# A change to a kernel

A Trainium2 kernel in raw Bass. Each change is traced through the code before it is run; then its result is given, and at the end why.

## The kernel

This version passes the check below. Parts that the changes do not touch are left out, as marked.

~~~python
from contextlib import ExitStack
from itertools import islice
import numpy as np
import concourse.bass as bass
import concourse.mybir as mybir
F32 = mybir.dt.float32
F32R = mybir.dt.float32r
BF16 = mybir.dt.bfloat16
ALU = mybir.AluOpType
ACT = mybir.ActivationFunctionType
AX = mybir.AxisListType
ds = bass.ds
P = 128
BATCH = 64
# ... lines 15 to 18 left out
GROUPS = BATCH // GT
# ... lines 20 to 24 left out
    def __init__(self, sem, credit=0):
        self.sem, self.credit, self.base = sem, credit, credit
# ... lines 27 to 30 left out
class Claim:
    def __init__(self, sem, base, credit, total):
        self.sem, self.base, self.credit, self.total = sem, base, credit, total
    def at(self, n):
        return n + self.base
    def free(self, n):
        return n + 1 + (self.base - self.credit)
def for_groups(eng, body, peel=1):
# ... lines 39 to 41 left out
    for left in range(2 * peel - 1, -1, -1):
        body(GROUPS - 1 - left, 1 - left % 2, left)
def three_passes(eng, out, lhs, rhs, start=True, stop=True):
    eng.matmul(out, lhs[0], rhs[0], start=start, stop=False)
    eng.matmul(out, lhs[0], rhs[1], start=False, stop=False)
    return eng.matmul(out, lhs[1], rhs[0], start=False, stop=stop)
# ... lines 48 to 82 left out
    def claim(self, name, total, credit=0, owner=None):
# ... lines 84 to 90 left out
        for who, sem, credit in self.credits:
# ... lines 92 to 95 left out
        self.claim, self.n = claim, 0
# ... lines 97 to 123 left out
    def pool(self, eng, g, par=0):
# ... lines 125 to 228 left out
class TailLayerNorm(LayerNorm):
    def __init__(self, core, tail, bias=None, dest=None, once=False):
        self.core, self.batch, self.bias, self.once = core, tail, bias, once
# ... lines 232 to 256 left out
class TailRanges:
    SUMMED = BATCH - GT
    def __init__(self, core, added, place):
        self.core, self.added = core, added
        cl, G, cut = core.claim, GROUPS - 1, place
# ... lines 262 to 282 left out
    def scalar(self, eng, t):
        known = isinstance(t, int)
        if not known or 1 <= t <= self.SUMMED:
            eng.wait_ge(self.added.sem, self.added.at(t))
# ... lines 287 to 289 left out
        if not known or t >= GT:
# ... lines 291 to 294 left out
    def extremes(self, eng, g):
        b = ds(GT * g, GT)
        eng.wait_ge(self.added.sem, self.added.at(GT * g + GT))
# ... lines 298 to 317 left out
    def vector(self, eng, t):
        k = t % GT
        eng.wait_ge(self.added.sem, self.added.at(t + 1))
# ... lines 321 to 347 left out
class Setup(Phase):
# ... lines 349 to 388 left out
        eng.affine_select(out=c.ident[:, :], in_=c.ident[:, :], compare_op=ALU.not_equal, fill=1.0,
                          base=0, pattern=[[-1, P]], channel_multiplier=1)\
# ... lines 391 to 394 left out
        eng.memset(c.eps[:, :], EPS).then_inc(self.const_ready.sem, 1)
        eng.wait_ge(self.const_ready.sem, self.const_ready.at(5))
    def tensor(self, eng):
        c = self.core
        eng.wait_ge(self.const_ready.sem, self.const_ready.at(3))
        self.attention.fold_tensor(eng)
        for n in range(self.BANKS):
            for q in range(4):
                if 16 * q in self.cols(n) or n == 0 == q:
                    eng.wait_ge(self.ctx_loaded[q].sem, self.ctx_loaded[q].at(16))
            if n >= self.RING:
                eng.wait_ge(self.lo_done.sem, self.lo_done.at(n - self.RING + 1))
            for j, b in enumerate(self.cols(n)):
                mm = eng.transpose(c.bank(n % self.RING)[0:CDIM, j * KEYS:(j + 1) * KEYS],
                                   self.rows[:, b, :], c.ident[0:KEYS, 0:KEYS])
            mm.then_inc(self.ctx_turned.sem, 1)
    def scalar(self, eng):
        c = self.core
        self.attention.fold_scalar(eng)
        for n in range(self.BANKS):
            w = len(self.cols(n)) * KEYS
            s = slice(self.PER * n * KEYS, self.PER * n * KEYS + w)
            eng.wait_ge(self.ctx_turned.sem, self.ctx_turned.at(n + 1))
            eng.activation(c.ct_hi[:, s], c.bank(n % self.RING)[0:CDIM, 0:w], ACT.Copy)\
               .then_inc(self.hi_done.sem, 1)
    def vector(self, eng):
        c = self.core
        self.attention.fold_vector(eng)
        for n in range(self.BANKS):
            w = len(self.cols(n)) * KEYS
            s = slice(self.PER * n * KEYS, self.PER * n * KEYS + w)
            eng.wait_ge(self.hi_done.sem, self.hi_done.at(n + 1))
            eng.tensor_tensor(c.ct_lo[:, s], c.bank(n % self.RING)[0:CDIM, 0:w], c.ct_hi[:, s].bitcast(F32),
                              ALU.subtract).then_inc(self.lo_done.sem, 1)
        eng.wait_ge(self.const_ready.sem, self.const_ready.at(5))
        eng.wait_ge(self.lo_done.sem, self.lo_done.at(self.BANKS))
        eng.sem_inc(self.done.sem, 1)
class CrossAttention(Phase):
    WIN = 8
    WINDOWS = BATCH // WIN
    KBLOCK = P // WIN
    BLOCKS = -(-KEYS // KBLOCK)
# ... lines 437 to 445 stand in the diff
        H = heads
        self.rows = H * KEYS
        self.chunks = -(-self.rows // P)
        self.full = self.rows // P
        self.uses = -(-self.chunks // GT)
        self.banks = [6, 6, 4] if H == 16 else [4, 4]
        self.NB = len(self.banks)
        self.pairs = H // 2
        self.quads = H // 4
        self.vuses = self.BLOCKS * self.quads
        self.units = self.vuses // 2
        self.rounds = self.units // self.STAGES
        self.key_plan = (4, 3, 2, 5, 4, 5, 2, 7) if H == 16 else (2, 2, 1, 2, 2, 2, 2, 3)
        self.val_plan = (3, 4, 4, 2, 3, 2, 2, 0) if H == 16 else (2, 1, 2, 1, 2, 2, 0, 0)
        self.plan = self.make_plan()
        self.tail = self.make_plan(last=True)
        self.first = self.vuses + H + self.key_plan[-1]
        self.per_window = 2 * H + self.vuses
        self.gcyc = GT * self.uses + 1
        sb, ctx = core.sb, ExitStack()
        self.scope = ctx
        n = lambda s: f"{name}_{s}"
        self.mt_hi = sb(ctx, n("mt_hi"), [CDIM, H, P], F32R)
        self.mt_lo = sb(ctx, n("mt_lo"), [CDIM, H, P], F32R)
        self.vo_hi = sb(ctx, n("vo_hi"), [CDIM, H, P], F32R)
        self.vo_lo = sb(ctx, n("vo_lo"), [CDIM, H, P], F32R)
        self.bias = sb(ctx, n("bias"), [P, P], F32)
        if self.affine:
            self.gb = sb(ctx, n("gamma_beta"), [P, 2], F32)
        if self.masked:
            self.mask_u8 = sb(ctx, n("mask_u8"), [P, KEYS], mybir.dt.uint8)
            self.mask_add = sb(ctx, n("mask_add"), [P, self.banks[0], KEYS], F32R)
            self.ident_r = sb(ctx, n("ident_r"), [P, P], F32R)
            self.some_key = sb(ctx, n("some_key"), [P, 2], F32)
        self.zt = sb(ctx, n("zt"), [P, 2, GT * P], F32)
        self.e = sb(ctx, n("e"), [P, 2, self.rows], F32)
        self.pt = sb(ctx, n("pt"), [P, self.chunks, P], F32)
        self.val = sb(ctx, n("val"), [P, 2, self.chunks, P], F32)
        self.mx = sb(ctx, n("mx"), [P, H], F32)
        self.sm = sb(ctx, n("sm"), [P, H], F32)
        self.rs = sb(ctx, n("rs"), [P, H], F32)
        with ExitStack() as prep:
# ... lines 488 to 492 left out
            if setup:
                setup.attention = self
                setup.rows = sb(prep, "ctx_rows", [KEYS, BATCH, CDIM], F32)
        self.keys = sb(ctx, n("keys"), [P, 2, GT, H, KEYS], F32)
        self.ctw = [sb(ctx, n("window" + h), [CDIM, KEYS * self.WIN], F32R) for h in ("hi", "lo")]
        self.std2 = sb(ctx, n("std2"), [P, BATCH], F32) if tail and self.setup else None
        self.stage_scope = ExitStack()
        self.stage = sb(self.stage_scope, n("stage"), [P, self.STAGES, self.PART * P], F32)
        if not tail:
# ... lines 502 to 517 left out
        self.ln = TailLayerNorm(core, known, self.bias) if known else LayerNorm(core, twice, self.bias)
        self.next_stats = TailStats(core, self.std2) if tail else None
# ... lines 520 to 552 left out
                for _ in range(self.val_plan[i]):
                    mine.append(("v", v, place))
                    v, place = v + 1, place + 1
            plan.append(mine)
        return plan
    def plan_of(self, i, last):
        return (self.tail if last else self.plan)[i]
    def use(self, w, place):
        return self.first + w * self.per_window + place
    def key_group(self, i):
        return 1 + (i + 1) // GT
    def keys_use(self, w, par, b, last):
        head = sum(self.head_span(b)) - 1
        for i in range(3) if par == 0 else range(3, 7):
            for kind, h, place in self.plan_of(i, last):
                if kind == "k" and h == head:
                    return self.use(w, place)
        return self.use(w - 1, next(place for kind, h, place in self.plan[-1] if kind == "k" and h == head))
    def value_use(self, w, v):
        if w == 0:
            return v
        return self.use(w - 1, next(place for mine in self.plan for kind, n, place in mine
                                    if kind == "v" and n == v))
    def value_rows(self, v):
        block = v // self.quads
        return self.WIN * min(self.KBLOCK, KEYS - self.KBLOCK * block)
    def t_use(self, w, i, j, last):
        par, k = i // GT, i % GT
        n = 1 + 2 * self.gcyc * w + self.gcyc * par + self.uses * k + j
        return n + (1 if k >= 2 and not (last and par == 1) else 0)
    def t_slot(self, i, j, last):
        return self.t_use(0, i, j, last) % 2
    def z_use(self, w, par):
        return 1 + 2 * self.gcyc * w + self.gcyc * par + 2 * self.uses
    def load_weights(self, eng):
        s, w, pairs = self.src, self.heads * HEAD // 2, self.pairs // 2
        for n in range(2):
            sem, cols = self.w_half[n].sem, slice(w * n, w * n + w)
            for dst, src in ((self.wq, s["wq"]), (self.wk, s["wk"]), (self.wv, s["wv"])):
                eng.dma_start(dst[:, cols], src[:, cols]).then_inc(sem, 16)
            eng.dma_start(self.wo[:, pairs * n:pairs * n + pairs, :], s["wo"][cols].rearrange("(p r) d -> r p d", r=P))\
               .then_inc(sem, 16)
# ... lines 595 to 602 stand in the diff
            if self.affine:
                eng.dma_start(self.gb[:, 0:1], s["gamma"].unsqueeze(1)).then_inc(sem, 16)
# ... lines 605 to 611 stand in the diff
            self.setup.load_x(eng)
        if self.next_stats and not self.setup:
            self.after.load(eng)
        if self.left:
            self.quant.load(eng)
        for u in range(self.units):
            self.store_values(eng, 0, u)
        self.load_values(eng, 0)
        self.load_values(eng, 1)
        for t in range(BATCH - 2):
            w, i = t // self.WIN, t % self.WIN
            if w + 1 < self.WINDOWS:
                for kind, v, _ in self.plan[i]:
                    if kind == "v" and v % 2 == 1:
                        self.store_values(eng, w + 1, v // 2)
            self.load_values(eng, t + 2)
            if self.next_stats and self.setup and t + 2 == self.WIN * (self.WINDOWS - 1):
                self.after.load(eng)
    def store_values(self, eng, w, u):
        block, part = u * 2 // self.quads, (u * 2 % self.quads) // 2
        slot, n = u % self.STAGES, self.value_rows(2 * u)
        eng.wait_ge(self.proj_copied.sem, self.proj_copied.at(self.value_use(w, 2 * u + 1) + 1))
        dst = self.v_dram[w, self.PART * part:self.PART * (part + 1), P * block:P * block + n, :]
        eng.dma_start(dst.rearrange("h r d -> r h d"),
                      self.stage[0:n, slot, :].rearrange("r (h d) -> r h d", d=P))\
           .then_inc(self.stored[slot].sem, 16)
    def load_values(self, eng, t):
        w, i = t // self.WIN, t % self.WIN
        if i == 0:
            for s in range(self.STAGES):
                eng.wait_ge(self.stored[s].sem, self.stored[s].at(16 * self.rounds * (w + 1)))
        if t >= 2:
            eng.wait_ge(self.sum_done.sem, self.sum_done.at(t - 1))
        src = self.v_dram[w].rearrange("h (k b) d -> (h k) b d", b=self.WIN)[:, i, :]
        n, sem = P * self.full, self.val_in[t % 2].sem
        eng.dma_start(self.val[:, t % 2, 0:self.full, :],
                      src[0:n].rearrange("(i p) d -> p i d", p=P)).then_inc(sem, 16)
        eng.dma_start(self.val[0:self.rows - n, t % 2, self.full, :], src[n:self.rows]).then_inc(sem, 16)
    def products_bank(self, p, s):
        return (self.core.ps_s if p % 2 == 0 else self.core.ps_p)[0:CDIM, s, :]
    def project_keys(self, eng, bank, g, h):
        c, cols = self.core, ds(GCOLS * g, GCOLS)
# ... lines 654 to 671 left out
    def turn_z(self, eng, g, u, slot):
        c = self.core
        eng.wait_ge(self.ln.z_ready.sem, self.ln.z_ready.at(GT * g + GT))
        eng.wait_ge(self.t_copied.sem, self.t_copied.free(u))
# ... lines 676 to 678 left out
    def turn_chunks(self, eng, j, src, use, slot):
        c = self.core
        eng.wait_ge(self.t_copied.sem, self.t_copied.free(use))
        for i in range(GT * j, min(GT * j + GT, self.chunks)):
            w = min(P, self.rows - P * i)
            mm = eng.transpose(c.ps_t[0:w, slot, (i % GT) * P:(i % GT + 1) * P],
                               src[:, P * i:P * i + w], c.ident[:, :])
        mm.then_inc(self.t_done.sem, 1)
    def scores(self, eng, t, b, zt, keys, first=False):
        c = self.core
        h0, nh = self.head_span(b)
        if not first:
            eng.wait_ge(self.shifted.sem, self.shifted.at(self.NB * (t - 1) + b + 1))
        o = c.ps_s[:, b, 0:nh * KEYS]
        mm = eng.matmul(o, zt, keys[:, h0:h0 + nh, :], start=True, stop=not self.masked)
        if self.masked:
            mask = self.mask_add[:, 0:nh, :].rearrange("p h k -> p (h k)")
            mm = eng.matmul(o, self.ident_r[:, :], mask, start=False, stop=True)
        mm.then_inc(self.scores_ready.sem, 1)
    def weighted_sum(self, eng, w, i, last, chunks):
        c, t = self.core, self.WIN * w + i
        if 0 in chunks:
            eng.wait_ge(self.val_in[i % 2].sem, self.val_in[i % 2].at(32 * (self.WIN // 2 * w + i // 2 + 1)))
            eng.wait_ge(self.res_done.sem, self.res_done.at(t))
        for n in chunks:
            r = min(P, self.rows - P * n)
            if n % GT == 0:
                eng.wait_ge(self.t_copied.sem, self.t_copied.at(self.t_use(w, i, n // GT, last) + 1))
            mm = eng.matmul(c.ps_o[:, (i % 2) * P:(i % 2 + 1) * P], self.pt[0:r, n, :],
                            self.val[0:r, i % 2, n, :], start=(n == 0), stop=(n == self.chunks - 1))
        if self.chunks - 1 in chunks:
            mm.then_inc(self.sum_done.sem, 1)
    def fold_tensor(self, eng):
        c = self.core
        def turn_weights(p):
            cols = slice(P * p, P * p + P)
            if p % (self.pairs // 2) == 0:
                half = self.w_half[p // (self.pairs // 2)]
                eng.wait_ge(half.sem, half.at(16 * 4))
            if p >= 2:
                eng.wait_ge(self.wt_ready.sem, self.wt_ready.at(p - 1))
            o = c.ps_t[:, p % 2, :]
            eng.transpose(o[:, 0:P], self.wq[:, cols], c.ident[:, :])
            eng.transpose(o[:, P:P + CDIM], self.wk[:, cols], c.ident[0:CDIM, 0:CDIM])
            eng.transpose(o[:, P + CDIM:P + 2 * CDIM], self.wv[:, cols], c.ident[0:CDIM, 0:CDIM])\
# ... lines 724 to 729 stand in the diff
            for s in range(2):
                r = slice(HEAD * s, HEAD * s + HEAD)
                o = self.products_bank(p, s)
                eng.matmul(o[:, 0:P], wt[r, P:P + CDIM], wt[r, 0:P], start=True, stop=True)
                mm = eng.matmul(o[:, P:2 * P], wt[r, P + CDIM:P + 2 * CDIM], self.wo[r, p, :],
                                start=True, stop=True)
            mm.then_inc(self.prod_done.sem, 1)
        turn_weights(0)
        for p in range(self.pairs):
            if p + 1 < self.pairs:
                turn_weights(p + 1)
            products(p)
        eng.wait_ge(self.lo_done.sem, self.lo_done.at(4 * self.pairs))
# ... lines 743 to 751 stand in the diff
            if u < self.vuses:
                self.project_values(eng, c.bank(u % 5), 0, u)
            else:
                self.project_keys(eng, c.bank(u % 5), (u - self.vuses) // H, (u - self.vuses) % H)
        self.turn_z(eng, 0, 0, 0)
        eng.wait_ge(self.t_copied.sem, self.t_copied.at(1))
        eng.wait_ge(self.proj_copied.sem, self.proj_copied.at(self.first))
        if self.masked:
            eng.wait_ge(self.mask_ready.sem, self.mask_ready.at(5))
        for k in range(2):
            for b in range(self.NB):
                self.scores(eng, k, b, self.zt[:, 0, k * P:(k + 1) * P], self.keys[:, 0, k], first=k == 0)
        def window(w, last):
            for i in range(self.WIN):
                t, par, k, n2 = self.WIN * w + i, i // GT, i % GT, (i + 2) % GT
                ends = last and par == 1
                par2 = par if n2 == k + 2 else 1 - par
                plan = iter(self.plan_of(i, last))
                def project_next(n=1):
                    for what in islice(plan, n):
                        self.project(eng, w, i, what, last)
                eng.wait_ge(self.probs_ready.sem, self.probs_ready.at(t + 1))
                for j in range(self.uses):
                    self.turn_chunks(eng, j, self.e[:, k % 2, :], self.t_use(w, i, j, last),
                                     self.t_slot(i, j, last))
                    if j < self.uses - 1:
                        project_next()
                if not (ends and k >= 2):
                    if k == 2:
                        eng.wait_ge(self.t_copied.sem, self.t_copied.at(self.z_use(w, par) + 1))
                    for b in range(self.NB):
                        if k == 2:
                            eng.wait_ge(self.proj_copied.sem,
                                        self.proj_copied.at(self.keys_use(w, par, b, last) + 1))
                        self.scores(eng, t + 2, b, self.zt[:, par2, n2 * P:(n2 + 1) * P], self.keys[:, par2, n2])
                        project_next()
                if k == 1 and not ends:
                    u = self.z_use(w, par)
                    self.turn_z(eng, 2 * w + par + 1, u, self.z_use(0, par) % 2)
                for j in range(self.uses):
                    self.weighted_sum(eng, w, i, last, range(GT * j, min(GT * j + GT, self.chunks)))
                    project_next(self.WIN if j == self.uses - 1 else 1)
# ... lines 794 to 812 left out
            self.copy_keys(eng, u, bank, self.key_group(i) % 2, n)
        else:
            self.copy_values(eng, u, bank, w + 1, n)
    def copy_zt(self, eng, par, u, slot):
        c = self.core
        eng.wait_ge(self.t_done.sem, self.t_done.at(u + 1))
        if self.affine:
            eng.activation(self.zt[:, par, :], c.ps_t[:, slot, :], ACT.Identity,
                           scale=self.gb[:, 0:1], bias=self.gb[:, 1:2]).then_inc(self.t_copied.sem, 1)
        else:
            eng.activation(self.zt[:, par, :], c.ps_t[:, slot, :], ACT.Copy)\
               .then_inc(self.t_copied.sem, 1)
    def copy_chunks(self, eng, j, dst, use, slot):
        c = self.core
        i0, i1 = GT * j, min(GT * j + GT, self.chunks)
        full = min(i1, self.full)
        eng.wait_ge(self.t_done.sem, self.t_done.at(use + 1))
        src = c.ps_t[:, slot, :].rearrange("p (i d) -> p i d", i=GT)
        if full > i0:
            mm = eng.activation(dst[:, i0:full, :], src[:, 0:full - i0, :], ACT.Copy)
        if full < i1:
            w = self.rows - P * full
            mm = eng.activation(dst[0:w, full, :], src[0:w, full - i0, :], ACT.Copy)
        mm.then_inc(self.t_copied.sem, 1)
    def exponentials(self, eng, t, par):
        eng.wait_ge(self.shifted.sem, self.shifted.at(self.NB * (t + 1)))
        eng.activation(self.e[:, par, :], self.e[:, par, :], ACT.Exp).then_inc(self.exp_ready.sem, 1)
    def fold_scalar(self, eng):
        c = self.core
        for p in range(self.pairs + 1):
            if p < self.pairs:
                eng.wait_ge(self.w_turned.sem, self.w_turned.at(p + 1))
                if p >= 2:
                    eng.wait_ge(self.prod_done.sem, self.prod_done.at(p - 1))
                eng.activation(self.wt[:, p % 2, :], c.ps_t[:, p % 2, 0:P + 2 * CDIM], ACT.Copy)\
                   .then_inc(self.wt_ready.sem, 1)
            if p >= 1:
                eng.wait_ge(self.prod_done.sem, self.prod_done.at(p))
                for s in range(2):
                    for w in range(2):
                        eng.activation((self.mt_hi, self.vo_hi)[w][:, 2 * (p - 1) + s, :],
                                       self.products_bank(p - 1, s)[:, w * P:(w + 1) * P], ACT.Copy,
# ... lines 855 to 863 stand in the diff
        for u in range(self.first):
            if u < self.vuses:
                self.copy_values(eng, u, c.bank(u % 5), 0, u)
            else:
                self.copy_keys(eng, u, c.bank(u % 5), (u - self.vuses) // H, (u - self.vuses) % H)
        self.copy_zt(eng, 0, 0, 0)
        self.exponentials(eng, 0, 0)
        def window(w, last):
            for i in range(self.WIN):
                t, par, k = self.WIN * w + i, i // GT, i % GT
                ends = last and par == 1
                more = not (ends and k == GT - 1)
                plan = iter(self.plan_of(i, last))
                def copy_next(n):
                    for what in islice(plan, n):
                        self.copy_proj(eng, w, i, what)
                if more and H == 8:
                    self.exponentials(eng, t + 1, (k + 1) % 2)
                for j in range(self.uses):
                    self.copy_chunks(eng, j, self.pt, self.t_use(w, i, j, last), self.t_slot(i, j, last))
                    if j < self.uses - 1:
                        copy_next(1)
                if more and H > 8:
                    self.exponentials(eng, t + 1, (k + 1) % 2)
                copy_next(self.NB)
                if k == 1 and not ends:
                    self.copy_zt(eng, 1 - par, self.z_use(w, par), self.z_use(0, par) % 2)
                copy_next(self.WIN)
                if self.left:
                    self.left.scalar(eng, t)
        first = 0
        if self.left:
            window(0, False)
            first = 1
        with eng.Fori(first, self.WINDOWS - 1) as w:
            window(w, False)
        window(self.WINDOWS - 1, True)
    def shift(self, eng, t, par):
        c = self.core
        by_head = lambda a, nh: a.rearrange("p (h k) -> p h k", h=nh)
        source = []
        for b in range(self.NB):
# ... lines 906 to 945 left out
    def vector(self, eng):
# ... lines 947 to 962 left out
        if not self.setup:
            self.ln.vector_stats(eng, 0)
        if not self.setup:
            self.fold_vector(eng)
        if self.setup:
            self.setup.wait_x(eng)
# ... lines 969 to 971 left out
        if self.left:
            self.quant.quantise_weights(eng)
# ... lines 974 to 976 left out
        def body(g, par, left):
            last = left == 0
            for k in range(GT):
# ... lines 980 to 992 left out
                if self.next_stats and t > 0:
                    eng.wait_ge(self.res_done.sem, self.res_done.at(t))
                    self.next_stats.tile(eng, t - 1)
# ... lines 996 to 999 left out
                if self.next_stats and self.setup and last:
                    self.after.prepare(eng, k)
        if self.next_stats:
# ... lines 1003 to 1007 left out
        if self.next_stats:
            self.next_stats.tile(eng, BATCH - 1)
# ... lines 1010 to 1012 left out
    def gpsimd(self, eng):
        eng.wait_ge(self.before.sem, self.before.at(1))
        if self.next_stats and not self.setup:
# ... lines 1016 to 1020 left out
        if self.left:
            self.left.gpsimd(eng)
            self.quant.over_partitions(eng, 0)
        eng.wait_ge(self.proj_done.sem, self.proj_done.at(self.vuses))
        self.copy_window(eng, 1)
        if self.next_stats and not self.setup:
            self.after.split_weights(eng)
        v_last = max(place for mine in self.plan for kind, _, place in mine if kind == "v")
        def groups(w, more):
            for g in (2 * w + 1, 2 * w + 2):
                self.ln.pool(eng, g)
                self.ln.pool_bias(eng, g)
                if self.next_stats and g >= 2:
                    self.next_stats.pool(eng, g - 2)
# ... lines 1035 to 1039 left out
        if self.next_stats:
# ... lines 1041 to 1052 left out
        if self.next_stats:
            for g in range(GROUPS - 3, GROUPS):
                self.next_stats.pool(eng, g)
# ... lines 1056 to 1064 left out
class Hidden(Phase):
    RING = 4
    row_bias = False
    def setup(self, before, widths, func, ln):
        core = self.core
        self.before, self.widths, self.func = before, widths, func
# ... lines 1071 to 1081 left out
        self.added = cl("added", G, credit=2, owner="vector")
# ... lines 1083 to 1100 left out
    def hidden(self, eng, g, par, first=False):
# ... lines 1102 to 1114 left out
    def output(self, eng, g, par, tiles=range(GT)):
        if 0 in tiles:
            self.wait_hidden(eng, g)
            eng.wait_ge(self.added.sem, self.added.free(g))
# ... lines 1119 to 1148 left out
    def copy_zt(self, eng, g, par, first=False):
# ... lines 1150 to 1159 left out
    def activate(self, eng, g, par, first=False):
        eng.wait_ge(self.added.sem, self.added.free(g))
# ... lines 1162 to 1185 left out
    def apply_gates(self, eng, g, par, which=range(5)):
        pass
    def add_output(self, eng, g, par):
# ... lines 1189 to 1195 left out
        eng.tensor_tensor(xg, self.obank(par).rearrange("p (k d) -> p k d", k=GT), xg, ALU.add)\
           .then_inc(self.added.sem, 1)
# ... lines 1198 to 1200 left out
    def vector_walk(self, eng):
# ... lines 1202 to 1206 left out
        def step(g, par, left):
            if left > 1:
                self.ln.vector_z(eng, g + 2)
            if self.next_stats and g > 0:
                eng.wait_ge(self.added.sem, self.added.at(g))
                self.next_stats.moments(eng, g - 1)
# ... lines 1213 to 1222 left out
            if self.next_stats and g > 0:
                self.next_stats.aggregate(eng, g - 1)
            self.add_output(eng, g, par)
        if self.next_stats:
# ... lines 1227 to 1230 left out
        eng.wait_ge(self.added.sem, self.added.at(GROUPS))
        eng.sem_inc(self.done.sem, 1)
        if self.next_stats:
            self.next_stats.vector(eng, GROUPS - 1)
# ... lines 1235 to 1242 left out
class SiluFfn(Hidden):
# ... lines 1244 to 1246 left out
    def __init__(self, core, before, attention):
# ... lines 1248 to 1251 left out
        attention.after = self
# ... lines 1253 to 1268 left out
        self.setup(before, [P] * C, ACT.Silu, TailLayerNorm(core, attention.next_stats, once=True))
        self.next_stats = TailStats(core)
# ... lines 1271 to 1317 left out
    def gpsimd(self, eng):
        for g in range(GROUPS):
            self.next_stats.pool(eng, g)
# ... lines 1321 to 1334 left out
class QuantFfn(Phase):
# ... lines 1336 to 1338 left out
    def __init__(self, core, before, attention):
        self.core, self.before = core, before
# ... lines 1341 to 1344 left out
        n = lambda s: "f1_" + s
        self.h = sb(ctx, n("h"), [P, GROUPS, C, GT * P], F32)
        self.wt = sb(ctx, n("wt"), [P, 2, C, P], BF16)
        self.b1 = sb(ctx, n("b1"), [P, C], F32)
        self.row = core.tail_mv[:, :, :].rearrange("p b s -> p (b s)").rearrange("p (s b) -> p s b", s=2)
        self.zu2 = sb(ctx, n("zu"), [P, GT * P], F32)
        self.zqt0 = sb(ctx, n("zqt"), [P, GT * P], BF16)
        self.ones = core.tail_rstd[:, :].bitcast(BF16)
        self.bias_rows = sb(ctx, n("bias_rows"), [P, P], BF16)
        self.rng = sb(ctx, n("rng"), [P, 2, GROUPS], F32)
        small = core.stats[:, :, :].rearrange("p k s -> p (k s)")
        self.red, self.all = (core.tail_stats[:, k, :].rearrange("p (s w) -> p s w", s=3) for k in range(2))
        self.sc = small[:, 0:16].rearrange("p (s w) -> p s w", s=2)
        self.ws = core.rstd2[:, :].rearrange("p (s w) -> p s w", s=2)
        ctx.close()
        last = GROUPS - 1
        self.w = self.h[:, last, 0:2, :].rearrange("p w (c d) -> p w c d", c=C)
        self.wq = self.h[:, last, 2, :].bitcast(BF16).rearrange("p (w c d) -> p w c d", w=2, c=C)
        attention.quant = self
        self.left = attention.left = TailRanges(core, attention.res_done,
                                                lambda g, k, a, b: self.h[:, last - 1 - g, k, a:b])
        self.bias = self.row[:, :, :].rearrange("p s b -> p (s b)")
        cl, G = core.claim, GROUPS
        self.loaded = cl("quant_loaded", 16 * 3)
        self.chain = Chain(cl("quant_step", 90))
        self.reduce_ready = cl("reduce_ready", 2)
        self.reduced = cl("reduced", 2)
        self.x_extremes = cl("x_extremes", 2)
        self.turned_extremes = cl("turned_extremes", 2)
        self.wq_ready = cl("wq_ready", 1)
        self.wt_turned = cl("turned", 2)
        self.wt_ready = cl("wt_ready", 2)
        self.scale_ready = cl("scale_ready", 2)
        self.late_ready = cl("late_scales", 2)
        self.shifted = cl("z_ready", GT * G)
        self.rounded = cl("zq_step", G)
        self.zq_turned = cl("zt_turned", G)
        self.zqt_ready = cl("zt_copied", G)
        self.hid_done = cl("hid_done", C * G)
        self.act_done = cl("act_done", C * G)
        self.ranged = cl("ranged", 2 * G)
        self.h_shifted = cl("h_shifted", G)
# ... lines 1387 to 1392 stand in the diff
        self.out_done = cl("out_done", G)
        self.added = cl("added", G, credit=2, owner="vector")
        self.done = cl("phase_done", 1)
    def zu(self, par):
        return self.core.z[:, :, :].rearrange("p k d -> p (k d)") if par == 0 else self.zu2[:, :]
    def zqt(self, par):
        return self.zqt0[:, :] if par == 0 else self.h[:, GROUPS - 1, 3, 2 * P:4 * P].bitcast(BF16)
    def hq(self, g, par, first, half):
        if first:
            return self.zu(half).bitcast(BF16)
        return self.h[:, 0, 2 * par + half, :].bitcast(BF16)
    def load(self, eng):
        s, sem = self.src, self.loaded.sem
        with self.core.nc.allow_non_contiguous_dma("small columns"):
            eng.dma_start(self.w[:, 0], s["W1"].rearrange("(c p) d -> p c d", p=P)).then_inc(sem, 16)
            eng.dma_start(self.w[:, 1], s["W2"].rearrange("p (c h) -> p c h", c=self.C)).then_inc(sem, 16)
            eng.dma_start(self.b1[:, :], s["b1"].rearrange("(c p) -> p c", p=P)).then_inc(sem, 16)
    def sync(self, eng):
        s = self.src
        eng.wait_ge(self.before.sem, self.before.at(1))
        eng.wait_ge(self.bias_clear.sem, self.bias_clear.at(2))
        for row in self.SPLIT:
            eng.dma_start(self.bias[row:row + 1, :], s["b2"].unsqueeze(0)).then_inc(self.bias_loaded.sem, 16)
    def over_partitions(self, eng, n):
        eng.wait_ge(self.reduce_ready.sem, self.reduce_ready.at(n + 1))
        eng.partition_all_reduce(self.all[:, 2 * n, :], self.red[:, 2 * n, :], P,
                                 bass.bass_isa.ReduceOp.max).then_inc(self.reduced.sem, 1)
    def gpsimd(self, eng):
        eng.wait_ge(self.before.sem, self.before.at(1))
        eng.memset(self.ones[:, :], 1.0).then_inc(self.bias_clear.sem, 1)
        eng.wait_ge(self.hid_done.sem, self.hid_done.at(self.C * GROUPS))
        eng.memset(self.bias[:, :], 0.0).then_inc(self.bias_clear.sem, 1)
        self.over_partitions(eng, 1)
    def scales(self, eng, n):
        mx, neg_mn = self.all[:, 1 + n, 0:1], self.all[:, 1 + n, 1:2]
        sc = lambda j: self.sc[:, n, j:j + 1]
        do = lambda ins: self.chain.step(eng, ins)
        do(eng.tensor_tensor(sc(5), mx, neg_mn, ALU.add))
        do(eng.tensor_scalar(sc(0), sc(5), 1.0 / 255.0, 1e-8, ALU.mult, ALU.max))
        do(eng.reciprocal(sc(1), sc(0)))
        do(eng.tensor_tensor(sc(5), neg_mn, sc(1), ALU.mult))
        do(eng.tensor_scalar(sc(5), sc(5), MAGIC, MAGIC, ALU.add, ALU.subtract))
# ... lines 1435 to 1459 left out
    def vector(self, eng):
        c, C, left = self.core, self.C, self.left
# ... lines 1462 to 1497 left out
        for_groups(eng, step, peel=2)
# ... lines 1499 to 1518 left out
        def integers(g, par, first=False):
# ... lines 1520 to 1523 left out
            eng.tensor_scalar(self.hq(g, par, first, 1), h, self.sc[:, 1, 6:7], None, ALU.add)\
               .then_inc(self.high_ready.sem, 1)
# ... lines 1526 to 1528 left out
        def step(g, par, left):
# ... lines 1530 to 1535 left out
            eng.scalar_tensor_tensor(out=xg, in0=c.bank(7 - 3 * par), scalar=self.sc[:, 1, 4:5], in1=xg,
                                     op0=ALU.mult, op1=ALU.add).then_inc(self.added.sem, 1)
        for_groups(eng, step, peel=2)
        eng.wait_ge(self.added.sem, self.added.at(GROUPS))
        eng.sem_inc(self.done.sem, 1)
    def wait_place(self, eng, g):
        eng.wait_ge(self.low_ready.sem, self.low_ready.at(1))
        eng.wait_ge(self.high_ready.sem, self.high_ready.at(1))
        eng.wait_ge(self.out_done.sem, self.out_done.at(g - 1))
    def tensor(self, eng):
# ... lines 1546 to 1583 left out
        for_groups(eng, step, peel=2)
        eng.wait_ge(self.bias_ready.sem, self.bias_ready.at(1))
        def output(g, par, first=False):
            o = c.bank(7 - 3 * par)
            eng.wait_ge(self.added.sem, self.added.free(g))
            eng.matmul(o, self.ones[:, :], self.bias_rows[:, :].unsqueeze(1).broadcast_to([P, GT, P]), start=True, stop=False)
            eng.wait_ge(self.low_ready.sem, self.low_ready.at(g + 1))
            eng.wait_ge(self.high_ready.sem, self.high_ready.at(g + 1))
# ... lines 1592 to 1603 left out
    def scalar(self, eng):
# ... lines 1605 to 1644 left out
        for_groups(eng, step, peel=2)
# ... lines 1646 to 1650 left out
        def integers(g, par, first=False):
# ... lines 1652 to 1655 left out
            eng.activation(self.hq(g, par, first, 0), h, ACT.Identity, bias=self.sc[:, 1, 6:7])\
               .then_inc(self.low_ready.sem, 1)
# ... lines 1658 to 1667 left out
        for_groups(eng, step, peel=2)
# ... lines 1669 to 1699 left out
class GatedFfn(Hidden):
# ... lines 1701 to 1707 left out
    def __init__(self, core, before, attention):
# ... lines 1709 to 1714 left out
        self.attention, attention.after = attention, self
# ... lines 1716 to 1739 left out
        self.setup(before, [P] * 4 + [H], ACT.Gelu, TailLayerNorm(core, attention.next_stats))
        self.tail = TailStats(core)
# ... lines 1742 to 1771 left out
        i, sem = self.i, self.loaded.sem
# ... lines 1773 to 1783 left out
        i, sem = self.i, self.w2_loaded.sem
# ... lines 1785 to 1807 left out
    def gpsimd(self, eng):
# ... lines 1809 to 1812 left out
        for g in range(GROUPS):
            if g + self.AHEAD + 1 < GROUPS:
                self.make_z(eng, g + self.AHEAD + 1)
            self.tail.pool(eng, g)
# ... lines 1817 to 1832 left out
    def logits(self, eng, g):
        use = self.logit_use(g)
        eng.wait_ge(self.zt_copied.sem, self.zt_copied.at(g + 1))
        eng.wait_ge(self.ring_taken.sem, self.ring_taken.free(use))
# ... lines 1837 to 1851 left out
    def spread_gates(self, eng, g, j):
        use = self.gate_use(g, j)
        eng.wait_ge(self.rows_copied.sem, self.rows_copied.at(2 * g + 1))
        eng.wait_ge(self.ring_taken.sem, self.ring_taken.free(use))
# ... lines 1856 to 1922 left out
        eng.activation(score, score, ACT.Exp, scale=-1.0).then_inc(self.exp_ready.sem, 1)
# ... lines 1924 to 1988 left out
    def vector(self, eng):
# ... lines 1990 to 2014 left out
        for g in range(GROUPS):
# ... lines 2016 to 2034 left out
            eng.wait_ge(self.added.sem, self.added.at(g + 1))
            self.tail.vector(eng, g)
# ... lines 2037 to 2068 left out
class WideAttention(Phase):
    MEANS_BANK = 1
    def __init__(self, core, before, gated):
        self.core, self.before = core, before
# ... lines 2073 to 2086 left out
        self.ln = TailLayerNorm(core, gated.tail, self.bias)
        self.tail = TailStats(core)
# ... lines 2089 to 2099 left out
        self.added = cl("added", G, credit=2, owner="vector")
        self.done = cl("phase_done", 1)
    def gpsimd(self, eng):
# ... lines 2103 to 2107 left out
        with eng.Fori(0, GROUPS - 2) as g:
            self.ln.pool_bias(eng, g + 2)
            self.tail.pool(eng, g)
        self.tail.pool(eng, GROUPS - 2)
        self.tail.pool(eng, GROUPS - 1)
    def tensor(self, eng):
# ... lines 2114 to 2143 left out
        def means(g):
            self.tail.wait(eng, g)
            for k in range(GT):
                b = GT * g + k
                eng.matmul(c.bank(self.MEANS_BANK)[:, BANK - BATCH + b:BANK - BATCH + b + 1],
                           c.x[:, b, :], self.tail.rstd[:, b:b + 1], start=True, stop=True)
        prepare(0, 0, True)
        scores(0, 0, True)
        def step(g, par, left):
# ... lines 2153 to 2165 left out
            eng.wait_ge(self.added.sem, self.added.at(g))
# ... lines 2167 to 2221 left out
    def vector(self, eng):
# ... lines 2223 to 2229 left out
        def step(g, par, left):
# ... lines 2231 to 2238 left out
            eng.tensor_tensor(xg, c.bank(7), xg, ALU.add).then_inc(self.added.sem, 1)
            if left > 0:
                self.softmax_back(eng, g + 1, 1 - par)
            eng.wait_ge(self.added.sem, self.added.at(g + 1))
            self.tail.vector(eng, g)
        for g in range(GROUPS):
            step(g, g % 2, GROUPS - 1 - g)
        eng.wait_ge(self.added.sem, self.added.at(GROUPS))
        eng.sem_inc(self.done.sem, 1)
class RoutedFfn(Phase):
# ... lines 2249 to 2257 left out
    def __init__(self, core, before, wide):
        self.core, self.before = core, before
        self.wide, self.batch, wide.routed = wide, wide.tail, self
# ... lines 2261 to 2264 left out
        with ExitStack() as beside:
# ... lines 2266 to 2272 left out
            self.gamma = sb(beside, n("gamma"), [P, P], F32)
            self.beta = sb(beside, n("beta"), [P, P], F32)
# ... lines 2275 to 2329 left out
        self.y_ready = cl("added", G, credit=2, owner="vector")
# ... lines 2331 to 2376 left out
    def load(self, eng):
        i, sem = self.i, self.loaded.sem
# ... lines 2379 to 2383 left out
        ld(self.gamma[:, :], i["gamma"].partition_broadcast(P))
        ld(self.beta[:, :], i["beta"].partition_broadcast(P))
# ... lines 2386 to 2390 left out
    def gpsimd(self, eng):
# ... lines 2392 to 2395 left out
        def add_beta(g):
            xg = c.x[:, ds(GT * g, GT), :]
            eng.wait_ge(self.zb_ready.sem, self.zb_ready.at(GT * g + GT))
            eng.tensor_tensor(xg, xg, row(self.beta), ALU.add).then_inc(self.y_pool.sem, 1)
        def finish(g, par):
# ... lines 2401 to 2408 left out
            eng.tensor_tensor(y, y, row(self.gamma), ALU.mult).then_inc(self.y_pool.sem, 1)
# ... lines 2410 to 2424 left out
        eng.tensor_tensor(xg, xg, row(self.beta), ALU.add).then_inc(self.last_var.sem, 1)
# ... lines 2426 to 2436 left out
    def tensor(self, eng):
        c, C, F, U, A = self.core, self.C, self.F, self.U, self.AHEAD
        eng.wait_ge(self.before.sem, self.before.at(1))
        def turn_z(g, par):
            eng.wait_ge(self.zb_ready.sem, self.zb_ready.at(GT * g + GT))
            eng.wait_ge(self.y_ready.sem, self.y_ready.free(g))
# ... lines 2443 to 2558 left out
    def vector(self, eng):
# ... lines 2560 to 2590 left out
        eng.scalar_tensor_tensor(out=self.zmean[:, :], in0=c.bank(3)[:, 0:BATCH], scalar=-1.0 / P,
                                 in1=self.zmean[:, :], op0=ALU.mult, op1=ALU.add)\
# ... lines 2593 to 2666 left out
        def step(g, par, left, first=False, second=False):
# ... lines 2668 to 2708 left out
        for k in range(GT):
            eng.scalar_tensor_tensor(out=y[:, 1, k, :], in0=y[:, 1, k, :], scalar=self.mv[:, k, 0:1],
                                     in1=self.gamma[:, :], op0=ALU.subtract, op1=ALU.mult)\
# ... lines 2712 to 2718 left out
            eng.scalar_tensor_tensor(out=xk, in0=self.y[:, 1, k, :], scalar=self.yr[:, 1, k:k + 1], in1=xk,
                                     op0=ALU.mult, op1=ALU.add).then_inc(self.last_out.sem, 1)
def cross_attention_ffn_kernel(nc, ins, out):
    with ExitStack() as ctx:
        core = Core(nc, ctx, ins, out)
        phases = build_phases(core)
        block = ctx.enter_context(nc.Block())
        @block.sync
        def _(sp):
            for ph in phases:
                ph.sync(sp)
        @block.gpsimd
        def _(pool):
            core.grant("gpsimd", pool)
            for ph in phases:
                ph.gpsimd(pool)
        @block.scalar
        def _(act):
            core.grant("scalar", act)
            for ph in phases:
                ph.scalar(act)
        @block.vector
        def _(dve):
            core.grant("vector", dve)
            for ph in phases:
                ph.vector(dve)
        @block.tensor
        def _(pe):
            for ph in phases:
                ph.tensor(pe)
def build_phases(core):
    i = core.ins
    setup = Setup(core)
    phases, last = [setup], setup.done
    def add(make, *args, **kw):
        nonlocal last
        phases.append(make(core, *args, before=last, **kw))
        last = phases[-1].done
    wkv = i["L0_xattn_Wkv"]
    add(CrossAttention, "a0", 16, i["L0_xattn_Wq"], wkv[:, 0:1024], wkv[:, 1024:2048],
        i["L0_xattn_Wo"], i["L0_xattn_bo"], twice=True,
        gamma=i["L0_xattn_ln_gamma"], beta=i["L0_xattn_ln_beta"],
# ... lines 2761 to 2769 stand in the diff
    add(WideAttention, gated=phases[-1])
    add(RoutedFfn, wide=phases[-1])
    return phases
_INS = ['x', 'ctx_768', 'mask_1x1xSxS2_bk0', 'L0_xattn_ln_gamma', 'L0_xattn_ln_beta', 'L0_xattn_Wq',
        'L0_xattn_Wkv', 'L0_xattn_Wo', 'L0_xattn_bo', 'L0_ffn_ln_gamma', 'L0_ffn_ln_beta',
        'L0_ffn_fc1_q', 'L0_ffn_fc1_scales', 'L0_ffn_fc1_bias', 'L0_ffn_fc2_q', 'L0_ffn_fc2_scales',
        'L0_ffn_fc2_bias', 'L1_xattn_Wq', 'L1_xattn_Wk', 'L1_xattn_Wv', 'L1_xattn_Wo', 'L1_xattn_bo',
        'L1_ffn_W1', 'L1_ffn_b1', 'L1_ffn_W2', 'L1_ffn_b2', 'L2_xattn_Wq', 'L2_xattn_Wk',
        'L2_xattn_Wv', 'L2_xattn_Wo', 'L2_xattn_bo', 'L2_ffn_gate_W', 'L2_ffn_W1', 'L2_ffn_b1',
        'L2_ffn_W2', 'L2_ffn_b2', 'L2_ffn_Ws1', 'L2_ffn_bs1', 'L2_ffn_Ws2', 'L2_ffn_bs2',
        'L2_ffn_route_scale', 'L3_xattn_Wq', 'L3_xattn_bq', 'L3_xattn_Wk', 'L3_xattn_bk',
        'L3_xattn_Wv', 'L3_xattn_bv', 'L3_ffn_W1', 'L3_ffn_b1', 'L3_ffn_W2', 'L3_ffn_b2',
        'L3_ffn_Wr', 'L3_ffn_br', 'L3_ffn_gamma', 'L3_ffn_beta']
def _arrays(inputs):
    arrays = {}
    for name in _INS:
        a = np.ascontiguousarray(inputs[name])
        arrays[f"in_{name}_dram"] = a.reshape(a.shape or (1,))
    return arrays
def _build(nc, arrays):
    aps = {}
    for name in _INS:
        a = arrays[f"in_{name}_dram"]
        aps[name] = nc.dram_tensor(f"in_{name}_dram", a.shape, mybir.dt.from_np(a.dtype),
                                   kind="ExternalInput").ap()
    out = nc.dram_tensor("out_0_dram", (BATCH, P, P), F32, kind="ExternalOutput").ap()
    cross_attention_ffn_kernel(nc, aps, out)
def kernel(**inputs):
    import concourse.bacc as _bacc
    from concourse.bass_utils import run_bass_kernel_spmd as _run
    nc = _bacc.Bacc("TRN2", target_bir_lowering=False, num_devices=1)
    arrays = _arrays(inputs)
    _build(nc, arrays)
    r = _run(nc, [arrays], core_ids=[0])
    return r.results[0]["out_0_dram"]
~~~

## The check

Each version is built for the chip and then run in the instruction-level simulator with its race detector on. The run must end, and the outputs must be finite and agree with the reference within bounds. A version can fail by a data race, a semaphore race, a deadlock, NaN or inf, wrong values, a read of memory that it has not written, or a refusal by the build. The simulator fills memory that was never written with NaN and refuses most reads of bytes that still belong to an earlier tile.

## Change 1, to the kernel above

~~~diff
--- before.py
+++ after.py
@@ -437,9 +437,11 @@
     STAGES = 5
     PART = 8
     def __init__(self, core, name, heads, wq, wk, wv, wo, bo, before, twice=False,
-                 gamma=None, beta=None, mask=None, setup=None, tail=False, early=None, known=None):
+                 gamma=None, beta=None, mask=None, setup=None, tail=False, early=None, known=None,
+                 banks_free=None):
         self.core, self.name, self.heads, self.before = core, name, heads, before
-        self.early, self.left, self.quant = early, None, None
+        self.early, self.left, self.quant = early or (), None, None
+        self.banks_free = banks_free
         self.setup = setup
         self.src = dict(wq=wq, wk=wk, wv=wv, wo=wo, bo=bo, gamma=gamma, beta=beta, mask=mask)
         self.masked, self.affine = mask is not None, gamma is not None
@@ -595,8 +597,8 @@
     def sync(self, eng):
         s = self.src
         if not self.setup:
-            free = self.early or self.before
-            eng.wait_ge(free.sem, free.at(1))
+            for claim, n in self.early:
+                eng.wait_ge(claim.sem, claim.at(n))
             self.load_weights(eng)
         sem = self.w_loaded.sem if self.loads else None
         with self.core.nc.allow_non_contiguous_dma("single columns"):
@@ -605,7 +607,7 @@
                 eng.dma_start(self.gb[:, 1:2], s["beta"].unsqueeze(1)).then_inc(sem, 16)
             if self.masked:
                 eng.dma_start(self.mask_u8[:, :], s["mask"]).then_inc(sem, 16)
-            if self.early:
+            if not self.setup:
                 eng.wait_ge(self.before.sem, self.before.at(1))
             eng.dma_start(self.bias[:, :], s["bo"].partition_broadcast(P)).then_inc(self.bias_loaded.sem, 16)
         if self.setup:
@@ -724,6 +726,8 @@
                .then_inc(self.w_turned.sem, 1)
         def products(p):
             eng.wait_ge(self.wt_ready.sem, self.wt_ready.at(p + 1))
+            if p == 1:
+                eng.wait_ge(self.before.sem, self.before.at(1))
             if p >= 2:
                 eng.wait_ge(self.lo_done.sem, self.lo_done.at(4 * (p - 1)))
             wt = self.wt[:, p % 2, :]
@@ -743,9 +747,12 @@
         eng.wait_ge(self.hi_done.sem, self.hi_done.at(4 * self.pairs))
     def tensor(self, eng):
         c, H = self.core, self.heads
+        if not self.setup:
+            if self.banks_free:
+                claim, n = self.banks_free
+                eng.wait_ge(claim.sem, claim.at(n))
+            self.fold_tensor(eng)
         eng.wait_ge(self.before.sem, self.before.at(1))
-        if not self.setup:
-            self.fold_tensor(eng)
         for u in range(self.first):
             if u >= 5:
                 eng.wait_ge(self.proj_copied.sem, self.proj_copied.at(u - 4))
@@ -855,9 +862,9 @@
                                        scale=(HEAD ** -0.5, 1.0)[w]).then_inc(self.hi_done.sem, 1)
     def scalar(self, eng):
         c, H = self.core, self.heads
-        eng.wait_ge(self.before.sem, self.before.at(1))
         if not self.setup:
             self.fold_scalar(eng)
+        eng.wait_ge(self.before.sem, self.before.at(1))
         if self.affine:
             eng.wait_ge(self.w_loaded.sem, self.w_loaded.at(16 * self.loads))
         eng.wait_ge(self.prod_done.sem, self.prod_done.at(self.pairs))
@@ -1387,6 +1394,7 @@
         self.h_rounded = cl("h_rounded", G)
         self.low_ready = cl("hq_low_ready", G)
         self.high_ready = cl("hq_high_ready", G)
+        self.places_read = [(self.low_ready, 10), (self.high_ready, 10)]
         self.bias_clear = cl("bias_clear", 2)
         self.bias_loaded = cl("bias_loaded", 16 * len(self.SPLIT))
         self.bias_ready = cl("bias_ready", 1)
@@ -2761,9 +2769,11 @@
         mask=i["mask_1x1xSxS2_bk0"].rearrange("a b q k -> (a b q) k"), setup=setup, tail=True)
     add(SiluFfn, attention=phases[-1])
     for name, heads in (("L1", 8), ("L2", 16)):
+        ahead = phases[-1]
         add(CrossAttention, "a" + name[1], heads, *(i[f"{name}_xattn_{w}"] for w in ("Wq", "Wk", "Wv", "Wo", "bo")),
-            tail=name == "L2", early=phases[-1].before if name == "L1" else None,
-            known=phases[-1].next_stats if name == "L1" else None)
+            tail=name == "L2", early=[(ahead.before, 1)] if name == "L1" else ahead.places_read,
+            known=ahead.next_stats if name == "L1" else None,
+            banks_free=(ahead.added, GROUPS - 1) if name == "L1" else None)
         if name == "L1":
             add(QuantFfn, attention=phases[-1])
     add(GatedFfn, attention=phases[-1])
~~~

### Trace

1. The hunks, in order.
 - `CrossAttention.__init__` takes `banks_free`; `early` becomes a list of (claim, count), empty if not given.
 - `sync`: the weight load waits on every pair in `early`; the bias load of both L1 and L2 then waits on `before`.
 - `products`: at p == 1 the tensor queue waits on `before`.
 - `tensor`: `fold_tensor` moves ahead of the `before` wait, behind `banks_free` if given.
 - `scalar`: `fold_scalar` moves ahead of the `before` wait.
 - `QuantFfn`: `places_read` = `low_ready` 10 and `high_ready` 10.
 - `build_phases`: L1 gets `early=[(ahead.before, 1)]` and `banks_free=(ahead.added, GROUPS - 1)`; L2 gets `early=ahead.places_read` and no `banks_free`.

2. Names. At L1 `ahead` is `SiluFfn`, where `Hidden.setup` sets `self.before` and `self.added`. At L2 `ahead` is `QuantFfn`, which sets `places_read`. `ahead.next_stats` and `ahead.added` are evaluated only for L1, because both are in conditional expressions. a0 has a setup and does not use the empty `early`. L1's sync wait is the same claim and count as before. Uses of `early` in left-out allocation lines, if any, cannot be seen.

3. Sizes. A bank is 512 fp32 and holds GT*P, so GT = 4 and GROUPS = 16. `hq` indexes places 0 to 3 of one group, which agrees with C = 4; one group of `h` is then 4*512*4 = 8192 bytes and all of `h` is 128 KiB. The plans give vuses 20 for H = 16, thus 5 blocks of 16 keys; 77 keys fit (6*77 = 462 ≤ 512; 1232 rows, 10 chunks, 9 full).

4. Do L2's early weight DMAs hit parts of `h` still in use? If the phase's allocations start where `h` starts: mt/vo take 4*8192 = 32768, bias 512 makes 33280, zt 4096 makes 37376, e 9856 makes 47232, pt 5120 makes 52352, val 10240 makes 62592, mx/sm/rs 192 make 62784. Four weights of 4096 each end at 79168. That is groups 7 to 9 of `h`, below 81920 where group 10 begins. The allocation of the weights is left out, but count 10 fits this layout exactly. `low_ready` at 10 means ScalarE has read its half of groups 0 to 9, and `high_ready` at 10 the same for VectorE; each is attached to the reading instruction. The reused place for integers is `h[:, 0, ...]`, bytes 0 to 8191, which the weights do not reach. The two waits cover both readers.

5. Does `fold_scalar`, now without its `before` wait, overwrite live memory at L2? Its first write is `self.wt[:, 0, :]`, after `w_turned` 1. The transposes behind it stand on the tensor queue after all of `QuantFfn.tensor`. The last `output(15)` waited on `low_ready` and `high_ready` at 16, so every read of `h` by ScalarE and VectorE is finished. Even if `wt` ends past 81920, it meets only groups already read.

6. The next writes outside `wt` are `mt_hi[:, 0:2]` and `vo_hi[:, 0:2]`, after `prod_done` 1. With the layout of step 4, mt_hi bytes 0 to 1023 lie on the par 0 integer place, which `output(14)` reads on the tensor engine. Could that matmul still be reading? The Trainium skill states that MATMULs start and complete in program order, and `prod_done` is attached to the last matmul of `products(0)`, issued after output 15. The par 0 place is therefore finished with. VectorE's writes there precede `high_ready`, on which the tensor engine waited.

7. LDWEIGHTS may be pulled ahead in the tensor queue, but the weights of the first transposes sit behind the `w_half` wait for 64, held by 4 DMAs of 16. No stale weight bytes can be loaded.

8. PSUM at L2. `bank(u % 5)`, three score banks and the naming suggest ps_s 0 to 2, ps_p 3 and 4, ps_t 5 and 6, ps_o 7; the definitions are left out. Quant's last reads by VectorE are `c.bank(7 - 3 * par)`: bank 7 for group 14 and bank 4 for group 15. Before the wait the fold writes ps_t and `products_bank(0, s)`, which is ps_s 0 and 1. `products(1)` would write ps_p, which includes bank 4; there `if p == 1:` waits on `before`, raised after `added` reaches 16. `turn_weights(2)`, issued before that, writes only ps_t and waits on `wt_ready` 1. The live banks stay untouched until the gate. The hidden-layer banks were evacuated before `low_ready`/`high_ready` 16.

9. PSUM at L1. Silu's output banks (`obank`) are left out. The tensor engine waits until 15 groups are added, so only group 15's output bank, par 1, can still be read. The fold then needs ps_t and ps_s 0 and 1. Whether par 1 lies among them is not printed. The wait at 15, not 16, releases the par 0 bank; no printed line shows a conflict with the par 1 bank.

10. L1's SBUF. wt and mt_hi/vo_hi heads 0 and 1 are written while Silu's last work may be open. Tensor work of Silu precedes the fold on its own queue, and ScalarE's first fold write waits for `w_turned` 1, raised by a transpose queued behind output 15, which waited for Silu's activations; the printed remainder is VectorE's `add_output`, reading PSUM and x and writing x, and tail statistics on VectorE and GpSimd, whose buffers are not in a printed phase allocation. No collision appears.

11. Can the earlier queue waits deadlock? Tensor: turn 0, turn 1, products 0, turn 2, then `before`. Scalar: copy wt 0, copy wt 1, four hi copies after `prod_done` 1, copy wt 0 again after `w_turned` 3, then wait on `prod_done` 2. `before` comes from VectorE after `added` 16, which needs only Quant's or Silu's finished tensor work. VectorE then reaches `fold_vector` and raises `lo_done` 4, which opens products 2. Nothing in that chain waits on the postponed scalar `before` wait. SP passes Quant's `bias_clear` and bias DMAs first; these need `hid_done`, not a2.

12. Semaphores. `low_ready`, `high_ready` and `added` only rise, and claims carry a base. `w_half` was last consumed by L1's fold, before Quant's tensor work. `hi_done` comes from ScalarE and `lo_done` from VectorE in the printed phases. The moved increments stay ordered through the tensor chain. Claims of left-out phases cannot be checked.

13. Other early work: L2's bias DMA and `self.after.load` both remain behind the `before` wait, as `if not self.setup:` now covers L2. GpSimd still starts with its own `before` wait.

14. Weighing. The riskiest new access is the weight DMA into groups 7 to 9 of `h`, closed by `(self.low_ready, 10), (self.high_ready, 10)`; next is bank 4, closed by the wait at p == 1. The unseen residue is Silu's par 1 output bank and the exact layout; a data race there would be the likeliest failure. The printed lines support a pass.

Verdict before the run: it passes the check (chance of passing: 77 in 100).

### Result

The version deadlocked.

~~~text
DeadlockException: Deadlock detected!
simulate(): machine quiescent with 52 timeline(s) still parked — deadlock:
  core 0 I-16533: parked on SemWait { wait: SyncWait { sync_type: semaphore, id: 109, ant_name: Some("phase_done"), wait_mode: sem_ge_imm, wait_value: Some(1), wait_reg: None }, receive_overhead_ns: 29 }
  core 0 I-3184: parked on SemWait { wait: SyncWait { sync_type: semaphore, id: 109, ant_name: Some("phase_done"), wait_mode: sem_ge_imm, wait_value: Some(1), wait_reg: None }, receive_overhead_ns: 35 }
[cut]
~~~

## Trying a fix

Both printed lines show a wait for `phase_done` (id 109) to reach 1; the other parked timelines are cut. Count 1 is likely `Setup`'s `done`, which is a0's `before`. `Setup.tensor` calls `self.attention.fold_tensor(eng)`, so the change's new lines under `if p == 1:` make the tensor queue wait there. `Setup.vector` raises `done` only after `lo_done` reaches `BANKS`. That needs `hi_done` from ScalarE, which needs `ctx_turned` from the transposes that `Setup.tensor` issues after the fold: a cycle. Step 11 checked only L1 and L2. A repair can keep the bank gate for those phases and drop it where the fold runs inside setup. `self.setup` tells them apart; removing the wait altogether would expose bank 4 at L2. `fold_scalar` has no such wait.

~~~diff
--- before.py
+++ after.py
@@ -727,5 +727,5 @@
         def products(p):
             eng.wait_ge(self.wt_ready.sem, self.wt_ready.at(p + 1))
-            if p == 1:
+            if p == 1 and not self.setup:
                 eng.wait_ge(self.before.sem, self.before.at(1))
             if p >= 2:
~~~

For a0 the tensor queue no longer waits on setup's own completion, so its fold has the waits of the passing kernel. L1 and L2 keep the wait at p == 1, and there VectorE can finish the preceding phase without the fold. The patch adds no access or count. The first fault stopped the run before either early fold ran, so a race on Silu's last output bank or on the left-out SBUF layout could still show. Chance of passing: 77 in 100.

The patched version passed the check.

The run confirms that the cycle is gone and that it hid no second fault that the check finds; the patched version was not run on a chip. The patch cures the fault and gives up nothing of the change, since the early folds at L1 and L2 stay. That removing the gate "would expose bank 4 at L2" rests on the left-out bank definitions and was not tested.

## Why change 1 failed

The deciding rule comes from the code: a queue cannot pass a wait that only its own later work can satisfy. Before the change `fold_tensor` held no wait on `before`. That wait stood in `CrossAttention.tensor`, which the tensor queue reaches for the first attention only after all of `Setup.tensor`. A chip would hang too (not run): the Trainium skill's page on debugging hangs lists unsatisfiable semaphore waits as a cause.

The trace in hindsight. Step 11 went wrong. It asked "Can the earlier queue waits deadlock?" but ran only the two later folds, saying "`before` comes from VectorE after `added` 16, which needs only Quant's or Silu's finished tensor work." It assumed that `fold_tensor` has only those callers.

Step 2 had set the first attention aside with "a0 has a setup and does not use the empty `early`", which is true, but `products` waits on `before`, not on `early`, and the first attention runs it too. The printed call in `Setup.tensor`, the line `setup.attention = self`, the line `phases, last = [setup], setup.done` and the argument `before=last` in `add` were enough to see this before the run. Step 14's "The printed lines support a pass" is therefore false as well.

Step 3's "77 keys fit" is not a derivation: 5 blocks of 16 allow 65 to 80 keys, and `KEYS` is not printed. Step 4's byte sum rests on that guess. The doubts in steps 8 and 9, about banks, did not come true: the patched version passed with those accesses unchanged.

To carry over. When a wait is added inside a helper that several phases call, list every caller and, for each, find who raises the awaited semaphore and whether that increment needs work queued after the wait.
